# A change to a kernel

A Trainium2 kernel in Tile for eight cores. Each change is traced through the code before it is run; then its result is given, and at the end why.

## The inputs

From the reference program:

~~~python
kernel_name = 'mk_vit_tower_cls_d1_tok_img512_r4_51b2c3'
~~~

The reference program's inputs, by name, type and shape, before any split over the cores:

~~~text
x: bfloat16 [64, 3, 96, 96]
cls_tok: bfloat16 [1, 1, 128]
L0_tok_w: bfloat16 [128, 768]
L0_tok_b: bfloat16 [128]
L0_attn_Wq: bfloat16 [128, 128]
L0_attn_Wk: bfloat16 [128, 128]
L0_attn_Wv: bfloat16 [128, 128]
L0_attn_Wb: bfloat16 [8, 128]
L0_attn_mixing: bfloat16 [8, 128]
L0_attn_Wd: bfloat16 [128, 128]
L0_attn_bd: bfloat16 [128]
L0_ffn_g1: bfloat16 [128, 8]
L0_ffn_g2: bfloat16 [8, 128, 8]
L0_ffn_W1: bfloat16 [8, 8, 128, 256]
L0_ffn_b1: bfloat16 [8, 8, 256]
L0_ffn_W2: bfloat16 [8, 8, 256, 128]
L0_ffn_b2: bfloat16 [8, 8, 128]
~~~

## The kernel

This version passes the check below.

~~~python
import numpy as np
import concourse.bass as bass
import concourse.tile as tile
import ml_dtypes
from concourse import mybir
from concourse.dve_ops import TENSOR_MUL_SAT
from concourse.kernels.custom_comms.mesh import tile_mesh_allgather_device
BF = mybir.dt.bfloat16
F32 = mybir.dt.float32
F16 = mybir.dt.float16
I32 = mybir.dt.int32
ENG = mybir.EngineType
ALU = mybir.AluOpType
ACTF = mybir.ActivationFunctionType
X = mybir.AxisListType.X
L = 37
NB = 8
T = NB * L
TP = 100
NT = 3
NTOK = TP * NT
BIG = 3.0e38
LAG = 2
AHEAD = 3
SB = 16.0
def input_shard_spec():
    return {"x": (("core_a", "core_b", "hbm"), None, None, None)}
def kernel(tc: tile.TileContext, ins: dict, outs: list) -> None:
    nc = tc.nc
    out = outs[0]
    x = ins["x"]
    consts = np.zeros((128, 128), np.float32)
    consts[:, :128] = np.eye(128)
    ind = np.zeros((2, NTOK), np.float32)
    for t in range(T):
        ind[1 if t % L == 0 else 0, t] = 1.0
    consts_d = nc.inline_tensor(consts.astype(ml_dtypes.bfloat16), name="consts_tab")
    uc = np.ones((128, 3 * TP), np.float32)
    uc[:TP, :TP] = np.triu(np.ones((TP, TP)), 1) - 1000.0 * np.eye(TP)
    io = np.zeros((128, 304), np.float32)
    io[:, 0:300] = np.arange(300)[None, :] - 1000.0
    for t in range(NT):
        io[:, 300 + t] = np.arange(128) + 128 * t - 1000.0
    uc_d = nc.inline_tensor(uc.astype(ml_dtypes.bfloat16), name="uc_tab")
    io_d = nc.inline_tensor(io.astype(np.float16), name="io_tab")
    ind_d = nc.inline_tensor(ind.astype(ml_dtypes.bfloat16), name="ind_tab")
    from contextlib import ExitStack
    with ExitStack() as es:
        wp = es.enter_context(tc.sbuf_pool(name="wp", bufs=1))
        front = ExitStack()
        dp = es.enter_context(tc.tile_pool(name="dp", bufs=1, space=bass.MemoryType.DRAM))
        ph = es.enter_context(tc.psum_pool(name="ph", bufs=1))
        vp = es.enter_context(tc.sbuf_pool(name="vp", bufs=1))
        sp = front.enter_context(tc.sbuf_pool(name="sp", bufs=1))
        pp = es.enter_context(tc.psum_pool(name="pp", bufs=1))
        def bank(shape, dtype, name):
            return pp.tile(shape, dtype, name=name, tag="w", bufs=6)
        xs = sp.tile([96, 3, 768], BF, name="xs")
        xv = x.rearrange("b c (k r) w -> c b k (r w)", r=8)
        tokw = sp.tile([128, 768], BF, name="tokw")
        wqk = sp.tile([128, 2, 128], BF, name="wqk")
        wvd_in = sp.tile([128, 2, 128], BF, name="wvd_in")
        nc.scalar.dma_start(out=tokw[:], in_=ins["L0_tok_w"][:, :])
        for c in range(3):
            eng = (nc.sync, nc.scalar, nc.sync)[c]
            for b0 in range(0, 8, 8):
                eng.dma_start(out=xs[:, c, :], in_=xv[c])
        idb = wp.tile([128, 128], BF, name="idb")
        nc.gpsimd.dma_start(out=idb[:], in_=consts_d[:, :])
        bw = sp.tile([64, 2, 256], BF, name="bw")
        nc.gpsimd.dma_start(out=bw[:, 0, :], in_=ins["L0_ffn_b1"].rearrange("g e h -> (g e) h"))
        nc.gpsimd.dma_start(out=bw[:, 1, :], in_=ins["L0_ffn_W1"].rearrange("g e d h -> (g e) d h")[:, 127, :])
        mw = sp.tile([16, 128], BF, name="mw")
        nc.gpsimd.dma_start(out=mw[0:8], in_=ins["L0_attn_mixing"][:, :])
        nc.gpsimd.dma_start(out=mw[8:16], in_=ins["L0_attn_Wb"][:, :])
        indt = sp.tile([2, NTOK], BF, name="indt")
        nc.gpsimd.dma_start(out=indt[:], in_=ind_d[:, :])
        bc2 = sp.tile([2, 128], BF, name="bc2")
        nc.gpsimd.dma_start(out=bc2[0:1], in_=ins["L0_tok_b"][None, :])
        nc.gpsimd.dma_start(out=bc2[1:2], in_=ins["cls_tok"][0])
        nc.sync.dma_start(out=wqk[:, 0, :], in_=ins["L0_attn_Wq"][:, :])
        nc.sync.dma_start(out=wqk[:, 1, :], in_=ins["L0_attn_Wk"][:, :])
        nc.scalar.dma_start(out=wvd_in[:, 0, :], in_=ins["L0_attn_Wv"][:, :])
        nc.scalar.dma_start(out=wvd_in[:, 1, :], in_=ins["L0_attn_Wd"][:, :])
        bd = sp.tile([1, 128], BF, name="bd")
        nc.sync.dma_start(out=bd[:], in_=ins["L0_attn_bd"][None, :])
        gt = sp.tile([128, 72], F32, name="gt")
        gtb = sp.tile([128, 72], BF, name="gtb")
        nc.sync.dma_start(out=gtb[:, 0:8], in_=ins["L0_ffn_g1"][:, :])
        nc.sync.dma_start(out=gtb[:, 8:72].rearrange("d (g e) -> d g e", g=8), in_=ins["L0_ffn_g2"].rearrange("g d e -> d g e"))
        b2n = wp.tile([64, 128], BF, name="b2n")
        nc.sync.dma_start(out=b2n[:], in_=ins["L0_ffn_b2"].rearrange("g e h -> (g e) h"))
        uct = wp.tile([128, 3 * TP], BF, name="uct")
        nc.sync.dma_start(out=uct[:], in_=uc_d[:, :])
        iot = wp.tile([128, 304], F16, name="iot")
        nc.sync.dma_start(out=iot[:], in_=io_d[:, :])
        w1s, w2s = [], []
        for g in range(8):
            w1s.append(wp.tile([128, 8, 256], BF, name=f"w1_{g}"))
            w2s.append(wp.tile([128, 8, 2, 128], BF, name=f"w2_{g}"))
        nc.scalar.preload_act_table_set("natural_log_exp_and_others")
        ones = sp.tile([1, 128], BF, name="ones")
        nc.vector.memset(ones[:], 1.0)
        epst = sp.tile([128, 1], F32, name="epst")
        nc.vector.memset(epst[:], 1e-5)
        pT = sp.tile([128, 6, 3 * 128], BF, name="pT")
        nc.vector.memset(pT[:, :, 0:T].rearrange("p k (b l) -> p k b l", l=L)[:, :, :, 0], 0.0)
        nc.vector.memset(pT[:, :, T:], 0.0)
        onesE = sp.tile([128, 2, 2, 16], BF, name="onesE")
        nc.vector.memset(onesE[:], 0.0)
        nc.vector.memset(onesE[:, 0, 0, :], 1.0)
        nc.vector.memset(onesE[:, 1, 1, :], 1.0)
        xnT = sp.tile([128, 7 * L + 64 + 1], BF, name="xnT")
        nc.vector.memset(xnT[:, NTOK:], 0.0)
        AT = sp.tile([128, NB * 8 * L + 32], BF, name="AT")
        nc.vector.memset(AT[:, NB * 8 * L:], 0.0)
        ctxT = sp.tile([128, NTOK], BF, name="ctxT")
        nc.vector.memset(ctxT[:, T:], 0.0)
        vm = sp.tile([128, 2, 4, 4, 2, 16], BF, name="vm")
        nc.vector.memset(vm[:], 0.0)
        mine = wp.tile([128, NT, 128], BF, name="mine")
        every = wp.tile([128, 8, NT * 128], BF, name="every")
        nc.vector.memset(mine[:], 0.0)
        for g in range(2):
            nc.gpsimd.memset(w1s[g][:, 0, 0:1], 0.0)
        vrow = sp.tile([64, 256], BF, name="vrow")
        vra = sp.tile([64, 256], F32, name="vra")
        nc.gpsimd.tensor_scalar(vra[:], bw[:, 0, :], 1.0 / SB, None, op0=ALU.mult)
        nc.gpsimd.tensor_tensor(vrow[:], vra[:], bw[:, 1, :], op=ALU.subtract)
        vd = dp.tile([64, 256], BF, name="vd")
        nc.gpsimd.dma_start(out=vd[:], in_=vrow[:])
        for g in range(2, 8):
            nc.gpsimd.tensor_copy(w1s[g][0:64, 0, 0:1], vrow[:, 0:1])
        for g in range(8):
            nc.gpsimd.tensor_copy(w2s[g][0:64, 0, 0, 0:1], vrow[:, 0:1])
        def ztile(shape, dtype, name, val=0.0):
            t = wp.tile(shape, dtype, name=name)
            flat = t[:].rearrange("p " + " ".join("abc"[:len(shape) - 1]) + " -> p (" + " ".join("abc"[:len(shape) - 1]) + ")") if len(shape) > 2 else t[:]
            nc.gpsimd.memset(flat.bitcast(F32) if dtype == BF else flat, val)
            return t
        selg = ztile([128, NT, 8], BF, "selg")
        cg = ztile([128, NT, 192], BF, "cg")
        xb = ztile([128, NT, 128], BF, "xb")
        posP = ztile([128, NT, 8], F32, "posP", 5000.0)
        vbs = {}
        def load1(g):
            nc.sync.dma_start(out=w1s[g][:], in_=ins["L0_ffn_W1"][g].rearrange("e d h -> d e h"))
        def loadv(g):
            vbs[g] = vp.tile([128, 8, 256], BF, name="vb", tag="vb", bufs=3)
            nc.sync.dma_start(out=vbs[g][:], in_=vd[g * 8:(g + 1) * 8, :].partition_broadcast(128))
            nc.gpsimd.tensor_tensor(w1s[g][:], w1s[g][:], vbs[g][:], op=ALU.add)
        def load2(g):
            nc.sync.dma_start(out=w2s[g][:], in_=ins["L0_ffn_W2"][g].rearrange("e (p j) d -> p e j d", j=2))
        load1(0)
        load1(1)
        loadv(0)
        loadv(1)
        XgT = ztile([128, 8, NTOK], BF, "XgT")
        cTs = ztile([128, 8, NTOK], BF, "cTs")
        load1(2)
        load2(0)
        loadv(2)
        Ysb = ztile([128, 8, 384], BF, "Ysb")
        for g in range(3, 8):
            load1(g)
            loadv(g)
            load2(g - 2)
        load2(6)
        load2(7)
        DTb = ztile([128, 3, NT, 328], BF, "DTb")
        idf = sp.tile([128, 128], F32, name="idf")
        nid = sp.tile([100, 100], BF, name="nid")
        nc.vector.tensor_copy(idf[:], idb[:])
        nc.vector.tensor_scalar(nid[:], idb[0:100, 0:100], -1.0, None, op0=ALU.mult)
        pw = bank([128, 6, 128], BF, "pw")
        for k in range(6):
            nc.tensor.transpose(pw[:, k, :], tokw[:, k * 128:(k + 1) * 128], idb[:])
        wT = sp.tile([128, 6, 128], BF, name="wT")
        nc.scalar.copy(wT[:], pw[:])
        xr = sp.tile([96, 3, 6, 8, 16], BF, name="xr")
        for c in range(3):
            nc.vector.tensor_copy(xr[:, c], xs[:, c].rearrange("p (i w j) -> p w i j", i=8, w=6))
            pt = bank([128, 6, 96], BF, f"pt{c}")
            for w in range(6):
                nc.tensor.transpose(pt[:, w, :], xr[:, c, w].rearrange("p i j -> p (i j)"), idb[0:96, 0:96])
            ptv = pt.rearrange("p w (b k s) -> p s b k w", b=8, s=2)
            for s in range(2):
                for bh in range(2):
                    bs = slice(bh * 4, bh * 4 + 4)
                    dst = pT[:, c * 2 + s, bh * 4 * L:(bh * 4 + 4) * L].rearrange("p (b l) -> p b l", l=L)[:, :, 1:37].rearrange("p b (k w) -> p b k w", w=6)
                    if s == 0:
                        nc.vector.tensor_copy(dst, ptv[:, s, bs])
                    else:
                        nc.scalar.copy(dst, ptv[:, s, bs])
        h_ps = ph.tile([128, NT, 128], F32, name="h_ps", tag="h", bufs=1)
        first = True
        for k in range(6):
            for j in range(NT):
                nc.tensor.matmul(h_ps[:, j, :], lhsT=pT[:, k, j:384:NT], rhs=wT[:, k, :], start=first, stop=False, skip_group_check=True)
                first = False
        for j in range(NT):
            nc.tensor.matmul(h_ps[0:TP, j, :], lhsT=indt[:, j::NT], rhs=bc2[:], start=False, stop=True, skip_group_check=True)
        pm = bank([128, 16], BF, "pm")
        nc.tensor.transpose(pm[:], mw[:], idb[0:16, 0:16])
        mwT = sp.tile([128, 16], F32, name="mwT")
        nc.vector.tensor_scalar(mwT[:], pm[:], 0.25, None, op0=ALU.mult)
        wkm = sp.tile([128, 8, 128], BF, name="wkm")
        for h in range(8):
            nc.vector.tensor_scalar(wkm[:, h, :], wqk[:, 1, :], mwT[:, h:h + 1], None, op0=ALU.mult)
        M = sp.tile([128, 8, 128], BF, name="M")
        pMs = []
        for i in range(2):
            pM = bank([128, 4, 128], F32, f"pM{i}")
            nc.tensor.matmul(pM[:], lhsT=wqk[:, 0, :], rhs=wkm[:, i * 4:(i + 1) * 4, :], start=True, stop=True)
            pMs.append(pM)
        wvd = sp.tile([128, 2, 128], BF, name="wvd")
        pv = bank([128, 2, 128], BF, "pv")
        nc.tensor.transpose(pv[:, 0, :], wvd_in[:, 0, :], idb[:])
        nc.tensor.transpose(pv[:, 1, :], wvd_in[:, 1, :], idb[:])
        po = tc.keep_in_program_order
        def norm_stats(src, name, pin):
            st = wp.tile([TP, NT, 6], F32, name=name + "st")
            mv = wp.tile([TP, NT, 2], F32, name=name + "mv")
            lv = wp.tile([TP, NT], F32, name=name + "lv")
            rs = wp.tile([TP, NT], F32, name=name + "rs")
            for j in range(NT):
                pin(nc.vector.bn_stats(st[:, j, :], src[0:TP, j, :]))
                pin(nc.vector.bn_aggr(mv[:, j, :], st[:, j, :]))
            pin(nc.scalar.activation(lv[:], mv[:, :, 1], ACTF.Ln, bias=epst[0:TP, :]))
            pin(nc.scalar.activation(rs[:], lv[:], ACTF.Exp, scale=-0.5))
            return mv, rs
        xn = sp.tile([TP, NT, 128], BF, name="xn")
        mv1, rs1 = norm_stats(h_ps, "l1", lambda i: i)
        for i in range(2):
            tc.keep_in_program_order(nc.scalar.copy(M[:, i * 4:(i + 1) * 4, :], pMs[i][:]))
        tc.keep_in_program_order(nc.scalar.copy(wvd[:], pv[:]))
        for j in range(NT):
            nc.vector.tensor_scalar(xn[:, j, :], h_ps[0:TP, j, :], mv1[:, j, 0:1], rs1[:, j:j + 1], op0=ALU.subtract, op1=ALU.mult)
        pxt = bank([128, NT, TP], BF, "pxt")
        for j in range(NT):
            nc.tensor.transpose(pxt[:, j, :], xn[:, j, :], idb[0:TP, 0:TP])
        nc.vector.tensor_copy(xnT[:, 0:NTOK].rearrange("p (t j) -> p j t", j=NT), pxt[:])
        ATv = AT[:, 0:NB * 8 * L].rearrange("p (b h l) -> p b h l", b=NB, h=8)
        for h in range(8):
            pA = bank([128, T], F32, f"pA{h}")
            nc.tensor.matmul(pA[:], lhsT=M[:, h, :], rhs=xnT[:, 0:T], start=True, stop=True)
            pAv = pA.rearrange("p (b l) -> p b l", b=NB)
            if h % 2 == 0:
                nc.vector.tensor_scalar(ATv[:, :, h, :], pAv, mwT[:, 8 + h:9 + h], None, op0=ALU.add)
            else:
                nc.scalar.activation(ATv[:, :, h, :], pAv, ACTF.Identity, bias=mwT[:, 8 + h:9 + h])
        for j in range(NT):
            nc.tensor.matmul(h_ps[0:TP, j, :], lhsT=ones[:, 0:TP], rhs=bd[:], start=False, stop=False, skip_group_check=True)
        cen = sp.tile([128, 128], F32, name="cen")
        nc.vector.tensor_scalar(cen[:], idf[:], -1.0 / 128, None, op0=ALU.add)
        nc.vector.tensor_copy(gt[:], gtb[:])
        pgc = bank([128, 72], F32, "pgc")
        nc.tensor.matmul(pgc[:], lhsT=cen[:], rhs=gt[:], start=True, stop=True)
        gc = sp.tile([128, 72], F32, name="gc")
        nc.scalar.copy(gc[:], pgc[:])
        pvv = bank([128, 4, 128], F32, "pvv")
        for b in range(8):
            o = 64 * (b % 2)
            nc.tensor.matmul(pvv[o:o + 64, b // 2, :], lhsT=xnT[:, b * L:b * L + 64], rhs=wvd[:, 0, :], start=True, stop=True, tile_position=(0, o))
        mxs, PTs = [], []
        pSs, pSTs = [], []
        for i in range(4):
            pS = bank([128, 6, L], F32, f"pS{i}")
            for q in range(6):
                b, ch = 2 * i + q // 3, q % 3
                o = b * 8 * L + ch * 100
                nc.tensor.matmul(pS[:, q, :], lhsT=AT[:, o:o + 128], rhs=xnT[:, b * L:(b + 1) * L], start=True, stop=True)
            mx = sp.tile([100, 6], BF, name=f"mx{i}")
            nc.vector.tensor_reduce(mx[:], pS[0:100], axis=X, op=ALU.max)
            mxs.append(mx)
        pvw = pvv.rearrange("p i (h two c) -> p i h two c", two=2, c=16)
        nc.scalar.copy(vm[:, 0, :, :, 0, :], pvw[:, :, :, 0, :])
        nc.scalar.copy(vm[:, 1, :, :, 1, :], pvw[:, :, :, 1, :])
        pCD = [pp.tile([128, 2, 4, L], F32, name="pCD0", tag="y", bufs=1), bank([128, 2, 4, L], F32, "pCD1")]
        for i in range(4):
            pST = bank([128, 8 * L], F32, f"pST{i}")
            for u in range(2):
                b, o = 2 * i + u, 64 * u
                nc.tensor.matmul(pST[o:o + 64, :], lhsT=xnT[:, b * L:b * L + 64], rhs=AT[:, b * 8 * L:(b + 1) * 8 * L], start=True, stop=False, tile_position=(0, o), skip_group_check=True)
            for u in range(2):
                o = 64 * u
                for ch in range(3):
                    n = 100 if ch < 2 else 96
                    nc.tensor.matmul(pST[o:o + 64, ch * 100:ch * 100 + n], lhsT=mxs[i][:, u * 3 + ch:u * 3 + ch + 1].to_broadcast([100, 64]), rhs=nid[:, 0:n], start=False, stop=ch == 2, tile_position=(0, o), skip_group_check=True)
            if i % 2 == 0:
                PTs.append(sp.tile([128, 2, 8, L], BF, name=f"PT{i}"))
            nc.scalar.activation(PTs[i // 2][:, i % 2], pST.rearrange("p (h l) -> p h l", h=8), ACTF.Exp)
        def head_sums(which, i, n):
            for hq in range(4):
                for par in range(2):
                    for u in range(2):
                        o = 64 * u
                        lt = (vm[o:o + L, par, i, hq] if which == 0 else onesE[o:o + L, par]).rearrange("p a c -> p (a c)")
                        nc.tensor.matmul(pCD[u][32 * hq:32 * hq + 32, which, i:i + n, :], lhsT=lt, rhs=PTs[i // 2][o:o + L, i % 2:i % 2 + n, 2 * hq + par, :],
                                         start=par == 0, stop=par == 1, tile_position=(o, 32 * hq), skip_group_check=True)
        for i in range(0, 4, 2):
            head_sums(0, i, 1)
            head_sums(1, i, 2)
            head_sums(0, i + 1, 1)
        ctv = ctxT[:, 0:T].rearrange("p (i u l) -> p u i l", u=2, l=L)
        for u in range(2):
            rD = sp.tile([128, 4, L], F32, name=f"rD{u}")
            lD = sp.tile([128, 4, L], F32, name=f"lD{u}")
            nc.scalar.activation(lD[:], pCD[u][:, 1], ACTF.Ln)
            nc.scalar.activation(rD[:], lD[:], ACTF.Exp, scale=-1.0)
            nc.vector.tensor_tensor(ctv[:, u], pCD[u][:, 0], rD[:], op=ALU.mult)
        for j in range(NT):
            nc.tensor.matmul(h_ps[0:TP, j, :], lhsT=ctxT[:, j:NTOK:NT], rhs=wvd[:, 1, :], start=False, stop=True, skip_group_check=True)
        hS = [wp.tile([TP, 128], F32, name=f"hS{j}") for j in range(NT)]
        xfT = [wp.tile([128, TP], F32, name=f"xfT{j}") for j in range(NT)]
        pxf = [bank([128, TP], F32, f"pxf{j}") for j in range(NT)]
        for j in range(NT):
            po(nc.scalar.copy(hS[j][:], h_ps[0:TP, j, :]))
        for j in range(NT):
            po(nc.tensor.transpose(pxf[j][:], hS[j][:], idf[0:TP, 0:TP]))
        pl = bank([TP, NT, 72], F32, "pl")
        for j in range(NT):
            po((nc.scalar.copy if j == 1 else nc.vector.tensor_copy)(xfT[j][:], pxf[j][:]))
            po(nc.tensor.matmul(pl[:, j, :], lhsT=xfT[j][:], rhs=gc[:], start=True, stop=True))
        st2, mv2 = wp.tile([TP, NT, 6], F32, name="st2"), wp.tile([TP, NT, 2], F32, name="mv2")
        lv2, rs2 = wp.tile([TP, NT], F32, name="lv2"), wp.tile([TP, NT], F32, name="rs2")
        mx8 = wp.tile([TP, NT, 8], F32, name="mx8")
        def stats(j):
            po(nc.vector.bn_stats(st2[:, j, :], hS[j][:]))
            po(nc.vector.bn_aggr(mv2[:, j, :], st2[:, j, :]))
        stats(0)
        stats(1)
        for j in range(NT):
            po(nc.vector.max(mx8[:, j, :], pl[:, j, 0:8]))
        po(nc.vector.tensor_tensor(selg[0:TP], pl[:, :, 0:8], mx8[:, :, 1:2].to_broadcast([TP, NT, 8]), op=ALU.is_ge))
        stats(2)
        po(nc.scalar.activation(lv2[:], mv2[:, :, 1], ACTF.Ln, bias=epst[0:TP, :]))
        po(nc.scalar.activation(rs2[:], lv2[:], ACTF.Exp, scale=-0.5))
        plv = pl.rearrange("p j (r e) -> p j r e", e=8)
        def rt(name, R, last=8):
            return wp.tile([TP, NT, R, last] if last else [TP, NT, R], F32, name=name)
        cntI = wp.tile([1, 4, 8], I32, name="cntI")
        cntF = wp.tile([1, 3, 8], F32, name="cntF")
        ppos = bank([TP, 4, 8], F32, "ppos")
        def slots():
            po(nc.tensor.matmul(ppos[:, 0:3, :], lhsT=uct[0:TP, 0:TP], rhs=selg[0:TP], start=True, stop=False, skip_group_check=True))
            for i in range(NT):
                po(nc.tensor.matmul(ppos[:, i + 1:4, :], lhsT=uct[0:TP, TP:2 * TP], rhs=selg[0:TP, i:i + 1, :].to_broadcast([TP, 3 - i, 8]), start=False, stop=i == 2, skip_group_check=True))
        def slots_out():
            po(nc.vector.tensor_copy(posP[0:TP], ppos[:, 0:3, :]))
            po(nc.vector.tensor_scalar(cntI[:, 1], ppos[0:1, 3, :], 48.0, None, op0=ALU.max))
        slots2 = [lambda t=t: po(nc.vector.tensor_scalar(cntF[:, t], cntI[:, 1], 128.0 * (t + 1), None, op0=ALU.is_gt)) for t in range(2)] + [
            lambda: po(nc.vector.tensor_scalar(cntI[:, 2:4], cntF[:, 0:2], 124.0, 4.0, op0=ALU.mult, op1=ALU.add)),
            lambda: po(nc.vector.tensor_tensor(cntF[:, 2], cntF[:, 0], cntF[:, 1], op=ALU.add)),
            lambda: po(nc.vector.tensor_scalar(cntI[:, 0], cntF[:, 2], 128.0, 128.0, op0=ALU.mult, op1=ALU.add))]
        why = "computed as max(count, 48) with a count of at most 300, as 4 or 128, or as 128, 256 or 384"
        regs = {}
        used = {}
        def pin_new(start):
            ins = nc.cur_bb.bb.instructions
            new = [i for i in ins[start:]]
            last = {}
            for i in ins[:start]:
                last[i.engine] = i
            for i in new:
                p = last.get(i.engine)
                if p is not None:
                    tc.add_manual_dep(i, p.name, mybir.DependencyInfo(mybir.DependencyClass.NoSync, mybir.DependencyReason.DATA), reason="program order")
                last[i.engine] = i
        def load_regs(engs, row, keys, lo, hi, why):
            n = len(keys)
            start = len(nc.cur_bb.bb.instructions)
            for eng, e in engs:
                _, vals = nc.values_load_multi_w_load_instructions(cntI[0:1, row:row + n, :].rearrange("p r g -> p (r g)"), engines=[eng], min_val=lo, max_val=hi, skip_runtime_bounds_check_because=why)
                base = used.get(eng, 0)
                used[eng] = base + 8 * n
                for q in range(2 * n):
                    rs = [e.shape_register(base + q * 4 + i) for i in range(4)]
                    e.move_shape(rs, [[(1, vals[q * 4 + i])] for i in range(4)])
                    for i in range(4):
                        regs[eng, keys[q // 2], (q % 2) * 4 + i] = rs[i]
            pin_new(start)
        def rP(ap, g):
            return ap.shape_from_register(regs[ENG.PE, "n", g])
        def rA(ap, g, key="n"):
            return ap.shape_from_register(regs[ENG.Activation, key, g])
        def rV(ap, g, key="n"):
            return ap.shape_from_register(regs[ENG.DVE, key, g])
        pb = wp.tile([128, 8, NTOK], F16, name="pb")
        D = wp.tile([128, 8, NT, NTOK], BF, name="D")
        def onehot(g):
            for j in range(NT):
                po(nc.vector.tensor_scalar(rV(D[:, g, j, :], g), rV(iot[:, 0:NTOK], g), posP[:, j, g:g + 1], None, op0=ALU.is_equal))
        def dispatch(g, alloc):
            px = alloc([128, NTOK], F32, "px")
            for j in range(NT):
                po(nc.tensor.matmul(rP(px[:], g), lhsT=xb[:, j, :], rhs=rP(D[:, g, j, :], g), start=j == 0, stop=j == NT - 1))
            po(nc.scalar.activation(rA(XgT[:, g, :], g), rA(px[:], g), ACTF.Copy))
        def slot_gates(g, alloc):
            pg = alloc([128, NTOK], F32, "pg")
            for j in range(NT):
                po(nc.tensor.matmul(rP(pg[:], g), lhsT=cg[:, j, 8 * g:8 * g + 128], rhs=rP(D[:, g, j, :], g), start=j == 0, stop=j == NT - 1))
            po(nc.scalar.activation(rA(cTs[0:8, g, :], g), rA(pg[0:8, :], g), ACTF.Copy))
        def posbc_mm(g, alloc):
            pq = alloc([128, NTOK], F32, "pq")
            for j in range(NT):
                po(nc.tensor.matmul(pq[:, j * TP:NTOK], lhsT=selg[:, j, g:g + 1].to_broadcast([128, 128]), rhs=uct[:, 0:NTOK - j * TP], start=j == 0, stop=j == NT - 1, skip_group_check=True))
            return lambda: po(nc.scalar.copy(pb[:, g, :], pq[:]))
        def posbc(g, alloc):
            posbc_mm(g, alloc)()
        tt, V, A = nc.vector.tensor_tensor, nc.vector, nc.scalar
        def bc8(ap, R):
            return ap.unsqueeze(3).to_broadcast([TP, NT, R, 8])
        class Level2:
            def __init__(self, r0, r1, nm):
                self.r0, self.R = r0, r1 - r0
                R = self.R
                self.lg = plv[:, :, r0:r1, :]
                self.m1, self.m2, self.den, self.rden, self.c1 = (rt(q + nm, R, 0) for q in ("m1", "m2", "den", "rden", "c1"))
                self.lz, self.ez, self.t2, self.sel, self.cu = (rt(q + nm, R) for q in ("lz", "ez", "t2", "sel", "cu"))
            def peak(self):
                po(V.tensor_reduce(self.m1[:], self.lg, axis=X, op=ALU.max))
            def diff(self):
                po(tt(self.lz[:], self.lg, bc8(self.m1[:], self.R), op=ALU.subtract))
            def exps(self):
                for j in range(NT):
                    po(A.activation(self.ez[:, j], self.lz[:, j], ACTF.Exp, scale=rs2[:, j:j + 1]))
            def tail(self):
                R, r = self.R, self.r0 - 1
                return [
                    lambda: po(V.scalar_tensor_tensor(self.t2[:], self.lz[:], 0.0, self.ez[:], op0=ALU.is_lt, op1=ALU.mult)),
                    lambda: po(V.tensor_reduce(self.m2[:], self.t2[:], axis=X, op=ALU.max)),
                    lambda: po(tt(self.sel[:], self.ez[:], bc8(self.m2[:], R), op=ALU.is_ge)),
                    lambda: po(V.tensor_scalar(self.den[:], self.m2[:], 1.0, None, op0=ALU.add)),
                    lambda: po(tt(self.cu[:], self.sel[:], self.ez[:], op=ALU.mult)),
                    lambda: po(V.reciprocal(self.rden[:], self.den[:])),
                    lambda: po(tt(self.c1[:], w1g[:, :, r:r + R], self.rden[:], op=ALU.mult)),
                    lambda: po(tt(cg[0:TP, :, 8 * r:8 * (r + R)].rearrange("p j (g e) -> p j g e", e=8), self.cu[:], bc8(self.c1[:], R), op=ALU.mult)),
                ]
        w1g = wp.tile([TP, NT, 8], F32, name="w1g")
        lza, ezA, cuA = (wp.tile([TP, NT, 8], F32, name=q) for q in ("lza", "ezA", "cuA"))
        denA, rdenA, nmr = (wp.tile([TP, NT], F32, name=q) for q in ("denA", "rdenA", "nmr"))
        g3 = [TP, NT, 8]
        slots()
        B0, B1 = Level2(1, 3, "b"), Level2(3, 9, "c")
        B0.peak()
        po(tt(lza[:], pl[:, :, 0:8], mx8[:, :, 0:1].to_broadcast(g3), op=ALU.subtract))
        B0.diff()
        B0.exps()
        slots_out()
        po(tt(lza[:], lza[:], rs2.unsqueeze(2).to_broadcast(g3), op=ALU.mult))
        po(V.scalar_tensor_tensor(nmr[:], mv2[:, :, 0], -1.0, rs2[:], op0=ALU.mult, op1=ALU.mult))
        po(A.activation(ezA[:], lza[:], ACTF.Exp))
        for j in range(NT):
            po(A.activation(xb[0:TP, j, :], h_ps[0:TP, j, :], ACTF.Identity, scale=rs2[:, j:j + 1], bias=nmr[:, j:j + 1]))
        plS = rt("plS", 6)
        po(A.copy(plS[:], plv[:, :, 3:9, :]))
        B1.lg = plS[:]
        for j in range(NT):
            po(V.tensor_scalar(D[:, 0, j, :], iot[:, 0:NTOK], posP[:, j, 0:1], None, op0=ALU.is_equal))
        c0, c1 = posbc_mm(0, bank), posbc_mm(1, bank)
        load_regs(((ENG.PE, nc.tensor),), 1, ["n"], 4, 384, why)
        load_regs(((ENG.Activation, nc.scalar),), 1, ["n"], 4, 384, why)
        tA = [
            lambda: po(tt(cuA[:], selg[0:TP], ezA[:], op=ALU.mult)),
            lambda: po(V.tensor_reduce(denA[:], cuA[:], axis=X, op=ALU.add)),
            lambda: po(V.reciprocal(rdenA[:], denA[:])),
            lambda: po(tt(w1g[:], cuA[:], rdenA.unsqueeze(2).to_broadcast(g3), op=ALU.mult)),
        ]
        tB = B0.tail()
        def fix():
            po(V.tensor_scalar(xb[0:TP, :, 127], xb[0:TP, :, 127], SB, None, op0=ALU.add))
        for f in (slots2[0], tA[0], tB[0], slots2[1], tA[1], tB[1], tA[2], slots2[2], tB[2], tA[3], tB[3], slots2[3], tB[4], fix, tB[5], slots2[4], tB[6], tB[7]):
            f()
        dispatch(0, bank)
        c0()
        c1()
        posbc(2, bank)
        load_regs(((ENG.PE, nc.tensor),), 2, ["t1", "t2"], 4, 384, why)
        c3, c4, c5 = [posbc_mm(i, bank) for i in (3, 4, 5)]
        load_regs(((ENG.DVE, nc.vector),), 0, ["y", "n"], 4, 384, why)
        slot_gates(0, bank)
        c3()
        c4()
        c5()
        front.close()
        hp = es.enter_context(tc.sbuf_pool(name="hp", bufs=1))
        misc = side = bank
        iof = wp.tile([128, NT], F32, name="iof")
        nc.vector.tensor_copy(iof[:], iot[:, 300:303])
        Xes, hs, ys, DTs = {}, {}, {}, {}
        Yts = [wp.tile([128, NT, 128], BF, name=f"Yt{i}") for i in range(2)]
        for t in Yts:
            nc.gpsimd.memset(t.rearrange("p t d -> p (t d)").bitcast(F32), 0.0)
        def gate(k):
            g, e = k // 8, k % 8
            if e == 0:
                Xes[g] = hp.tile([128, 8, NTOK], BF, name="Xe", tag="Xe", bufs=2)
            pc = misc([128, NTOK], F32, "pc")
            po(nc.tensor.matmul(rP(pc[:], g), lhsT=idb[:, e:e + 1].to_broadcast([128, 128]), rhs=rP(cTs[:, g, :], g), start=True, stop=True))
            po(nc.vector.custom_op(TENSOR_MUL_SAT, out=rV(Xes[g][:, e, :], g), in0=rV(pc[:], g), in1=rV(XgT[:, g, :], g), s0=BIG, s1=-BIG))
        def layer1(k):
            g, e = k // 8, k % 8
            w1v = w1s[g].rearrange("d e (p j) -> d e j p", j=2)
            h = hs[k] = hp.tile([128, 2, NTOK], BF, name="h", tag="h", bufs=5)
            for j in range(2):
                z = misc([128, NTOK], F32, "z")
                po(nc.tensor.matmul(rP(z[:], g), lhsT=w1v[:, e, j, :], rhs=rP(Xes[g][:, e, :], g), start=True, stop=True))
                po(nc.scalar.activation(rA(h[:, j, :], g), rA(z[:], g), ACTF.Relu))
        def layer2(k):
            g, e = k // 8, k % 8
            if e == 0:
                ys[g] = pp.tile([128, NTOK], F32, name="yg", tag="y", bufs=1)
            h = hs.pop(k)
            for j in range(2):
                po(nc.tensor.matmul(rP(ys[g][:], g), lhsT=w2s[g][:, e, j, :], rhs=rP(h[:, j, 0:NTOK], g), start=e == 0 and j == 0, stop=e == 7 and j == 1, skip_group_check=True))
            if e == 7:
                po(nc.scalar.activation(rA(Ysb[:, g, 0:NTOK], g), rA(ys[g][:], g), ACTF.Copy))
        def onehot_t(g):
            DT = DTs[g] = DTb[:, g % 3]
            for t in range(NT):
                po(nc.vector.tensor_scalar(DT[:, t, 0:NTOK], pb[:, g, :], iof[:, t:t + 1], None, op0=ALU.is_equal))
        def flip(g):
            pY = side([128, NT, 128], BF, "pY")
            for t in range(NT):
                po(nc.tensor.transpose(pY[:, t, :], Ysb[:, g, t * 128:(t + 1) * 128], idb[:]))
            po(nc.vector.tensor_copy(rV(Yts[g % 2].rearrange("p t d -> p (t d)"), g, "y"), rV(pY.rearrange("p t d -> p (t d)"), g, "y")))
        def combine(g):
            for t in range(NT):
                for j in range(NT):
                    lhsT = DTs[g][:, t, j * TP:j * TP + 128]
                    o, r = h_ps[:, j, :], Yts[g % 2][:, t, :]
                    if t > 0:
                        rg = regs[ENG.PE, f"t{t}", g]
                        o, r = o.shape_from_register(rg), r.shape_from_register(rg)
                    po(nc.tensor.matmul(o, lhsT=lhsT, rhs=r, start=False, stop=True, skip_group_check=True))
        def bias2():
            pcT = side([64, NT, TP], BF, "pcT")
            for j in range(NT):
                po(nc.tensor.transpose(pcT[:, j, :], cg[0:TP, j, 0:64], idb[0:TP, 0:TP]))
            cT = hp.tile([64, NT, TP], BF, name="cT")
            po(nc.vector.tensor_copy(cT[:], pcT[:]))
            return cT
        def bias2b(cT):
            for j in range(NT):
                po(nc.tensor.matmul(h_ps[0:TP, j, :], lhsT=cT[:, j, :], rhs=b2n[:], start=False, stop=True, skip_group_check=True))
        cTb = {}
        def b2a():
            cTb[0] = bias2()
        sides = {}
        def at(k, f, *args):
            sides.setdefault(k, []).append(lambda: f(*args))
        tC = B1.tail()
        at(0, onehot, 1)
        at(0, B1.peak)
        at(1, B1.diff)
        at(1, dispatch, 1, side)
        at(1, B1.exps)
        at(2, slot_gates, 1, side)
        at(3, onehot, 2)
        for i in range(8):
            at(3 + i // 2, tC[i])
        at(5, dispatch, 2, side)
        at(7, onehot, 3)
        at(8, slot_gates, 2, side)
        at(12, b2a)
        at(15, lambda: bias2b(cTb[0]))
        for g in range(1, 6):
            at(8 * g + 2, dispatch, g + 2, side)
            at(8 * g + 4, slot_gates, g + 2, side)
        for g in range(4, 8):
            at(8 * (g - 3) + 5, onehot, g)
        for g, k in ((6, 20), (7, 22)):
            at(k, posbc, g, side)
        for k in range(AHEAD):
            gate(k)
        for k in range(64 + LAG + 8):
            g, e = k // 8, k % 8
            if k + AHEAD < 64:
                gate(k + AHEAD)
            if k < 64:
                layer1(k)
            for f in sides.get(k, ()):
                f()
            if e == 1 and 0 < g <= 8:
                onehot_t(g - 1)
            if e == LAG + 1 and 0 < g <= 8:
                flip(g - 1)
            if e == LAG + 3 and 0 < g <= 8:
                combine(g - 1)
            if LAG <= k < 64 + LAG:
                layer2(k - LAG)
        nc.vector.tensor_copy(mine[0:TP], h_ps[0:TP])
        tile_mesh_allgather_device(tc, every[:], mine.rearrange("p j d -> p (j d)"), "R p f -> S p R f", replica_groups=[list(range(8))])
        ov = out.rearrange("(r b) l d -> r (b l) d", r=8)
        n = T // NT
        nc.sync.dma_start(out=ov[:, 0:n * NT, :].rearrange("r (p j) d -> p r (j d)", j=NT), in_=every[0:n])
        nc.scalar.dma_start(out=ov[:, n * NT:T, :].rearrange("r (p j) d -> p r (j d)", p=1), in_=every[n:n + 1, :, 0:(T - n * NT) * 128])
~~~

## The check

Each version is built for the chip and then run in the instruction-level simulator with its race detector on. The run must end, and the outputs must be finite and agree with the reference within bounds. A version can fail by a data race, a semaphore race, a deadlock, NaN or inf, wrong values, a read of memory that it has not written, or a refusal by the build. The simulator fills memory that was never written with NaN and refuses most reads of bytes that still belong to an earlier tile. Tile gives a tile its slot at its first write; tiles of one tag take their slots in the order in which the code first writes them, while other ready work may be reordered; a deadlock over slots is found when the kernel is built. The race detector takes semaphore waits and drains, with what follows from them, as order. Queue order serves between TensorE's matmuls and transposes, except in the row-tile case below; on another engine it does not order a compute instruction's write after an earlier compute instruction's read, whatever the distance. It also counts as data races, when nothing orders them, two engines on one PSUM bank and 32-partition quadrant, reads included; two matmuls from different row tiles of one tiling mode into one bank and quadrant; and two Pool instructions in which different Q7 cores both read or both write the same 16 partitions, the cores being counted from each operand's start partition. A wait on an engine's compute instruction covers its earlier compute instructions. Most reads of SBUF or PSUM bytes last written under another tensor's name are refused, padding included.

## Change 1, to the kernel above

~~~diff
--- before.py
+++ after.py
@@ -451,16 +451,16 @@
         po(tt(lza[:], lza[:], rs2.unsqueeze(2).to_broadcast(g3), op=ALU.mult))
         po(V.scalar_tensor_tensor(nmr[:], mv2[:, :, 0], -1.0, rs2[:], op0=ALU.mult, op1=ALU.mult))
         po(A.activation(ezA[:], lza[:], ACTF.Exp))
-        for j in range(NT):
-            po(A.activation(xb[0:TP, j, :], h_ps[0:TP, j, :], ACTF.Identity, scale=rs2[:, j:j + 1], bias=nmr[:, j:j + 1]))
         plS = rt("plS", 6)
         po(A.copy(plS[:], plv[:, :, 3:9, :]))
         B1.lg = plS[:]
+        load_regs(((ENG.Activation, nc.scalar),), 1, ["n"], 4, 384, why)
+        for j in range(NT):
+            po(A.activation(xb[0:TP, j, :], h_ps[0:TP, j, :], ACTF.Identity, scale=rs2[:, j:j + 1], bias=nmr[:, j:j + 1]))
         for j in range(NT):
             po(V.tensor_scalar(D[:, 0, j, :], iot[:, 0:NTOK], posP[:, j, 0:1], None, op0=ALU.is_equal))
-        c0, c1 = posbc_mm(0, bank), posbc_mm(1, bank)
-        load_regs(((ENG.PE, nc.tensor),), 1, ["n"], 4, 384, why)
-        load_regs(((ENG.Activation, nc.scalar),), 1, ["n"], 4, 384, why)
+        cps = [posbc_mm(0, lambda sh, dt, nm: pp.tile(sh, dt, name=nm, tag="y", bufs=1))] + [posbc_mm(i, bank) for i in range(1, 5)]
+        load_regs(((ENG.PE, nc.tensor),), 1, ["n", "t1", "t2"], 4, 384, why)
         tA = [
             lambda: po(tt(cuA[:], selg[0:TP], ezA[:], op=ALU.mult)),
             lambda: po(V.tensor_reduce(denA[:], cuA[:], axis=X, op=ALU.add)),
@@ -472,17 +472,15 @@
             po(V.tensor_scalar(xb[0:TP, :, 127], xb[0:TP, :, 127], SB, None, op0=ALU.add))
         for f in (slots2[0], tA[0], tB[0], slots2[1], tA[1], tB[1], tA[2], slots2[2], tB[2], tA[3], tB[3], slots2[3], tB[4], fix, tB[5], slots2[4], tB[6], tB[7]):
             f()
+        cps[0]()
         dispatch(0, bank)
-        c0()
-        c1()
-        posbc(2, bank)
-        load_regs(((ENG.PE, nc.tensor),), 2, ["t1", "t2"], 4, 384, why)
-        c3, c4, c5 = [posbc_mm(i, bank) for i in (3, 4, 5)]
+        cps[1]()
+        cps[2]()
+        cps.append(posbc_mm(5, bank))
         load_regs(((ENG.DVE, nc.vector),), 0, ["y", "n"], 4, 384, why)
         slot_gates(0, bank)
-        c3()
-        c4()
-        c5()
+        for c in cps[3:]:
+            c()
         front.close()
         hp = es.enter_context(tc.sbuf_pool(name="hp", bufs=1))
         misc = side = bank
~~~

### Trace

1. The diff, in order:
   - Hunk 1a: the three `xb[0:TP, j, :]` activations (ScalarE, reading bank `h_ps`) move behind `plS` and behind the ScalarE `load_regs(..., 1, ["n"], ...)`, which itself moves up.
   - Hunk 1b: `c0, c1` become `cps`, holding `posbc_mm(0)` in tag "y" and `posbc_mm(1..4)` in tag "w".
   - Hunk 1c: the PE `load_regs` becomes one call, row 1, keys `["n", "t1", "t2"]`, before the `for f in (slots2[0], ...)` loop.
   - Hunk 2: `cps[0]()` goes before `dispatch(0, bank)`. The PE load of `["t1", "t2"]` after the loop is dropped. `posbc(2)` and `c3, c4, c5` become `cps[1]`, `cps[2]`, then `cps[3:]`.

2. ScalarE load moved up. It takes `cntI[0:1, 1:2, :]`, eight int32 values. The writer is `po(nc.vector.tensor_scalar(cntI[:, 1], ppos[0:1, 3, :], 48.0, None, op0=ALU.max))` inside `slots_out()`, called before `lza` is scaled and so before the moved load. The dependency on that VectorE write is traced and Tile puts in the wait. Shape-register base is still 0 for this engine. This move is sound.

3. `xb` moved down. Its inputs are `rs2`, `nmr` and `h_ps`, all produced earlier. Its next users are `fix` (VectorE, column 127), in the loop after it, and `dispatch(0)` after that. `pin_new` chains the load to the ScalarE instruction before it, here the `plS` copy, and `po` keeps the copies in order. No read of `xb` lies between the old place and the new one. Closed by `fix` still following.

4. Does `posbc_mm(0)` in tag "y" fit a bank and find its slot? The tile is [128, 300] F32, 1200 bytes per partition, inside one 2 KiB bank. The earlier "y" holder is `pCD0`, last read by the `ctv[:, u]` multiply for u = 0, well before. The next holder is `ys[0]`, first written by `layer2(0)` at k = 2, after `cps[0]()` has copied `pq` to `pb[:, 0, :]`. Tags of banks still sum to 1 + 1 + 6 = 8. Closed.

5. Do the six "w" slots jam? Written in order: `pl`, `ppos`, pq1, pq2, pq3, pq4, then `px`, pq5, `pg`. When `px` is first written, pq1 to pq4 occupy four slots. `pl` is released by `lza`, `B0.diff` and the `plS` copy, and `ppos` by `slots_out`; all of these precede in the code and need nothing from `px`. So `px` and pq5 take those two slots. `pg` needs one of six back: the ScalarE order is pb0 copy, `px` copy, `cps[1]`, `cps[2]`, then the `pg` copy, and the `px` copy waits on the `px` matmuls, not on `pg`. `px` in turn needs `xb`, `fix`, `D[:, 0]` and the PE registers. No loop forms here, provided the PE load itself can issue.

6. The merged PE load. `n = len(keys)` is 3, so the source is `cntI[0:1, row:row + n, :]` = `cntI[0:1, 1:4, :]`, 24 int32 values. q runs 0 to 5. q = 0, 1 fill key "n" from row 1. q = 2, 3 fill "t1" from values 8 to 15, which is row 2. q = 4, 5 fill "t2" from values 16 to 23, row 3. Bases run from 0 to 20 and `used` ends at 24, the same total as 8 + 16 before. The key mapping is right.

7. Who writes rows 2 and 3 of `cntI`, and when? `cntI = wp.tile([1, 4, 8], I32, name="cntI")` carries no memset. The writers in the file are:
   - row 1: `slots_out`;
   - rows 2 and 3: `slots2[2]`, `nc.vector.tensor_scalar(cntI[:, 2:4], cntF[:, 0:2], 124.0, 4.0, ...)`;
   - row 0: `slots2[4]`.

   The entries of `slots2` are lambdas, so building the list issues nothing. They run in `for f in (slots2[0], tA[0], tB[0], slots2[1], ..., slots2[2], ...)`, and that loop is below the merged load. In the old text the load at row 2 stood after the loop; the old row 1 load read only row 1.

8. Could Tile still put the write first? Dependencies are taken from the order in which instructions are traced. At the time of the load no writer of rows 2 and 3 exists, so no read-after-write edge can be made. When `slots2[2]` is traced later, it sees an earlier read of the same bytes and becomes a write after that read. The order enforced is therefore load first, write second, on every schedule. `cntI` is not reused under another tag, so nothing earlier fills those bytes under its name. The PE load reads 16 int32 values, 64 bytes, that were never written.

9. Is it a hang instead? `slots2[2]` now waits for the PE load; that load waits for pq0 to pq4 and row 1, none of which needs `slots2`. No cycle. Is it a data race? The two accesses are ordered, in the wrong direction. Even if the read went through, the garbage would sit in "t1" and "t2" until `combine(0)` shapes `h_ps` and `Yts` operands with it at k = 13 (e == LAG + 3 = 5, g = 1). `skip_runtime_bounds_check_because` removes the limit check on the loaded values.

10. Remaining places. The VectorE load `["y", "n"]` covers rows 0 and 1 and still follows the loop, so `slots2[4]` precedes it. Columns `pb[:, 3..5]` are copied by `cps[3:]`, which now holds pq3, pq4 and the appended pq5; all six rows 0 to 5 are covered once, and 6 and 7 remain in `sides`. The 24 values held at once by one load, against 16 before, might press on PE's register count; the printed lines do not show that limit.

11. Weighing. The slot and bank rearrangement closes, as do the moved `xb` and ScalarE load. The certain fault is the merged PE load taking `cntI` rows 2 and 3 before `slots2[2]` writes them, met as soon as that load executes. A refusal over register count is only a possibility. The forecast is a read of never-written memory.

Verdict before the run: it reads memory that it has not written, or goes out of bounds (chance of passing: 3 in 100).

### Result

The version read memory that it had not written, or went out of bounds.

~~~text
concourse.bass_interp.WorkerFailure: Worker process crashed during simulation: 1 (exit code 1), 2 (exit code 1), 3 (exit code 1), 4 (exit code 1), 5 (exit code 1), 6 (exit code 1), 7 (exit code 1), 8 (exit code 1)
Worker 1 raised RuntimeError: Attempt to read data for sbuf tensor cntI_656 (id: 101) accessed memory that's partially uninitialized
(The other workers' errors are in this exception's `raised`, and on stderr.)
~~~

## Trying a fix

Steps 7 and 8 found it: the message's `cntI_656`, partially uninitialized, is the tile whose rows 2 and 3 the TensorE load with keys `["n", "t1", "t2"]` reads before `slots2[2]`. Only that load must be split; row 1 may stay early.

~~~diff
--- before.py
+++ after.py
@@ -461,5 +461,5 @@
             po(V.tensor_scalar(D[:, 0, j, :], iot[:, 0:NTOK], posP[:, j, 0:1], None, op0=ALU.is_equal))
         cps = [posbc_mm(0, lambda sh, dt, nm: pp.tile(sh, dt, name=nm, tag="y", bufs=1))] + [posbc_mm(i, bank) for i in range(1, 5)]
-        load_regs(((ENG.PE, nc.tensor),), 1, ["n", "t1", "t2"], 4, 384, why)
+        load_regs(((ENG.PE, nc.tensor),), 1, ["n"], 4, 384, why)
         tA = [
             lambda: po(tt(cuA[:], selg[0:TP], ezA[:], op=ALU.mult)),
@@ -477,4 +477,5 @@
         cps[1]()
         cps[2]()
+        load_regs(((ENG.PE, nc.tensor),), 2, ["t1", "t2"], 4, 384, why)
         cps.append(posbc_mm(5, bank))
         load_regs(((ENG.DVE, nc.vector),), 0, ["y", "n"], 4, 384, why)
~~~

The early load reads only row 1, written by `slots_out`; the second is traced after `slots2[2]`, so it waits for rows 2 and 3. Shape-register bases remain 0 and 8, ending at 24, and no load exceeds 16 values. The new wait of TensorE on VectorE closes no cycle, since the loop needs neither `px` nor pq5. `pl` and `ppos` free two of six slots. Chance of passing: 90 in 100.

The patched version passed the check.

The run confirms that splitting the load gives rows 2 and 3 their writer first; the patched version was not run on a chip. The patch cures the fault and gives up the merged call. The try's "Only that load must be split" is too strong: the call could also move whole below the loop, which neither printed run tests. The moves of `xb`, the ScalarE load and `cps` passed only together.

## Why change 1 failed

Waits follow the order in which the code writes accesses down, so a write traced later is held behind the read and cannot supply it. The rule comes from the dependency tracking. Before the change, the load placed ahead of the loop covered row 1 alone, and the `["t1", "t2"]` load stood below it.

A chip would be harmed: stale bytes would become the shape registers "t1" and "t2", which size the `combine` matmuls, with the bounds check skipped by `skip_runtime_bounds_check_because`. That outcome is not run.

The trace in hindsight. The forecast before the first run was right, and steps 7 and 8 decided it.

Step 5 is incomplete in "`pl` is released by `lza`, `B0.diff` and the `plS` copy": `B0.peak` and the `mx8` and `selg` instructions also read `pl`. All of these precede `B0.diff` and the `plS` copy, so its conclusion stands. Step 1 is loose on hunk 2: `cps[1]()` replaces `c1()`, and `cps[2]()` replaces `posbc(2, bank)`.

The pass of the patched version bears out steps 2 to 5 for the moves that it keeps: the ScalarE load, `xb`, the tag "y" bank and the order of the "w" tiles. It does not test step 9, because its load of rows 2 and 3 follows `slots2[2]`. Nor does it settle step 10's doubt over register count, because no load in it takes 24 values. The first run does: its error was raised during simulation, so the build had already accepted the load of 24 values.

To carry over. When several register loads are merged into one that spans more rows, find the writer of every row in the span and check that it is called, not merely defined as a lambda, before the merged load.
